# Moving the row-maximum stores into QO from the gpsimd queue to the scalar queue, placed by a new "nrows" item in the plan

A Trainium2 kernel in raw Bass, reviewed for correctness before it was run.

## The reference

~~~python
import numpy as np
import jax
import jax.numpy as jnp
def _softmax(x, axis=-1):
    return jax.nn.softmax(x, axis=axis)
def _gelu(x):
    return jax.nn.gelu(x, approximate=True)
def _silu(x):
    return jax.nn.silu(x)
def _sigmoid(x):
    return jax.nn.sigmoid(x)
def _layernorm(x, axis=-1, eps=1e-05):
    m = jnp.mean(x, axis=axis, keepdims=True)
    v = jnp.var(x, axis=axis, keepdims=True)
    return (x - m) / jnp.sqrt(v + eps)
def _scatter_add(tgt, idx, src, axis=0):
    return tgt.at[idx].add(src)
def _segment_sum(src, seg, n):
    return jax.ops.segment_sum(src, seg, n)
kernel_name = 'mk_adaln_d1_jaxref_r4_254cea'
def setup_inputs(seed: int=0):
    np.random.seed(seed)
    _w = jnp.asarray
    def _L0_attn_setup():
        import jax, jax.numpy as jnp
        import numpy as np
        D = 256
        H = 16
        HD = D // H
        B = 2
        T = 512
        def _apply_rotary(x, rope):
            x1, x2 = (x[..., ::2], x[..., 1::2])
            sin, cos = (rope[..., ::2], rope[..., 1::2])
            return jnp.concatenate([x1 * cos - x2 * sin, x1 * sin + x2 * cos], axis=-1)
        key = jax.random.key(seed)
        k0, k1, k2 = jax.random.split(key, 3)
        s = 1.0 / np.sqrt(D)
        return {'x': jax.random.normal(k0, (B, T, D), dtype=jnp.float32), 'qkv_w': jax.random.normal(k1, (D, 3 * D), dtype=jnp.float32) * s, 'qkv_b': jnp.zeros((3 * D,), dtype=jnp.float32), 'out_w': jax.random.normal(k2, (D, D), dtype=jnp.float32) * s, 'out_b': jnp.zeros((D,), dtype=jnp.float32)}
    _L0_attn_in = _L0_attn_setup()
    def _L0_ffn_setup():
        import jax, jax.numpy as jnp
        import numpy as np
        B, S, H = (1, 512, 256)
        E = 16
        I = 192
        TOPK = 4
        G = 4
        TOPK_G = 2
        SCALE = 2.5
        N_SHARED = 1
        def _route(x, gate_w, gate_bias):
            n = x.shape[0]
            logits = jnp.einsum('nh,eh->ne', x.astype(jnp.float32), gate_w)
            scores = jax.nn.sigmoid(logits)
            sb = scores + gate_bias
            gs = sb.reshape(n, G, E // G)
            group_scores = jnp.sum(jax.lax.top_k(gs, 2)[0], axis=-1)
            _, gidx = jax.lax.top_k(group_scores, TOPK_G)
            gmask = jnp.sum(jax.nn.one_hot(gidx, G, dtype=sb.dtype), axis=1)
            emask = jnp.repeat(gmask, E // G, axis=-1)
            masked = jnp.where(emask > 0, sb, -jnp.inf)
            _, tidx = jax.lax.top_k(masked, TOPK)
            w = jnp.take_along_axis(scores, tidx, axis=1)
            w = w / (jnp.sum(w, axis=-1, keepdims=True) + 1e-20)
            return (tidx, w * SCALE)
        key = jax.random.key(seed)
        ks = jax.random.split(key, 9)
        def rn(k, shape, scale=0.02):
            return jax.random.normal(k, shape, dtype=jnp.float32) * scale
        return dict(hidden_states=jax.random.normal(ks[0], (B, S, H), dtype=jnp.float32), gate_w=rn(ks[1], (E, H)), gate_bias=jax.random.normal(ks[2], (E,), dtype=jnp.float32) * 0.1, w1=rn(ks[3], (E, I, H)), w2=rn(ks[4], (E, H, I)), w3=rn(ks[5], (E, I, H)), ws1=rn(ks[6], (I * N_SHARED, H)), ws2=rn(ks[7], (H, I * N_SHARED)), ws3=rn(ks[8], (I * N_SHARED, H)))
    _L0_ffn_in = _L0_ffn_setup()
    _L0_c = _w((lambda *s: np.random.randn(*s).astype(np.float32) * 0.05)(4, 256))
    _L0_wmod = _w((lambda *s: np.random.randn(*s).astype(np.float32) * 0.05)(256, 6 * 256) * 256 ** (-0.5))
    _d = {'L0_attn_x': _L0_attn_in['x'], 'L0_attn_qkv_w': _L0_attn_in['qkv_w'], 'L0_attn_qkv_b': _L0_attn_in['qkv_b'], 'L0_attn_out_w': _L0_attn_in['out_w'], 'L0_attn_out_b': _L0_attn_in['out_b'], 'L0_ffn_gate_w': _L0_ffn_in['gate_w'], 'L0_ffn_gate_bias': _L0_ffn_in['gate_bias'], 'L0_ffn_w1': _L0_ffn_in['w1'], 'L0_ffn_w2': _L0_ffn_in['w2'], 'L0_ffn_w3': _L0_ffn_in['w3'], 'L0_ffn_ws1': _L0_ffn_in['ws1'], 'L0_ffn_ws2': _L0_ffn_in['ws2'], 'L0_ffn_ws3': _L0_ffn_in['ws3'], 'L0_c': _L0_c, 'L0_wmod': _L0_wmod}
    _x0 = _d['L0_attn_x']
    _d['L0_attn_x'] = jax.random.normal(jax.random.fold_in(jax.random.key(seed), 1), (4, 2048, 256), dtype=_x0.dtype)
    del _x0
    return _d
def reference(L0_attn_x, L0_attn_qkv_w, L0_attn_qkv_b, L0_attn_out_w, L0_attn_out_b, L0_ffn_gate_w, L0_ffn_gate_bias, L0_ffn_w1, L0_ffn_w2, L0_ffn_w3, L0_ffn_ws1, L0_ffn_ws2, L0_ffn_ws3, L0_c, L0_wmod):
    def _L0_attn_ref(x, qkv_w, qkv_b, out_w, out_b):
        import jax, jax.numpy as jnp
        import numpy as np
        D = 256
        H = 16
        HD = D // H
        B = 2
        T = 512
        def _apply_rotary(x, rope):
            x1, x2 = (x[..., ::2], x[..., 1::2])
            sin, cos = (rope[..., ::2], rope[..., 1::2])
            return jnp.concatenate([x1 * cos - x2 * sin, x1 * sin + x2 * cos], axis=-1)
        Bx, Tx, Dm = x.shape
        qkv = (x @ qkv_w + qkv_b).reshape(Bx, Tx, 3, H, HD).transpose(2, 0, 3, 1, 4)
        q, k, v = (qkv[0], qkv[1], qkv[2])
        inv_freq = 1.0 / 10000.0 ** (jnp.arange(0, HD, 2, dtype=jnp.float32) / HD)
        t = jnp.arange(Tx, dtype=jnp.float32)
        freqs = t[:, None] * inv_freq[None, :]
        rope = jnp.concatenate([jnp.sin(freqs), jnp.cos(freqs)], axis=-1)
        q = _apply_rotary(q, rope)
        k = _apply_rotary(k, rope)
        scale = HD ** (-0.5)
        scores = jnp.einsum('bhqd,bhkd->bhqk', q, k) * scale
        causal_mask = jnp.triu(jnp.ones((Tx, Tx), dtype=bool), 1)
        scores = jnp.where(causal_mask, -jnp.inf, scores)
        attn = jax.nn.softmax(scores, axis=-1)
        out = jnp.einsum('bhqk,bhkd->bhqd', attn, v)
        out = out.transpose(0, 2, 1, 3).reshape(Bx, Tx, Dm)
        return out @ out_w + out_b
    def _L0_ffn_ref(hidden_states, gate_w, gate_bias, w1, w2, w3, ws1, ws2, ws3):
        import jax, jax.numpy as jnp
        import numpy as np
        B, S, H = (1, 512, 256)
        E = 16
        I = 192
        TOPK = 4
        G = 4
        TOPK_G = 2
        SCALE = 2.5
        N_SHARED = 1
        def _route(x, gate_w, gate_bias):
            n = x.shape[0]
            logits = jnp.einsum('nh,eh->ne', x.astype(jnp.float32), gate_w)
            scores = jax.nn.sigmoid(logits)
            sb = scores + gate_bias
            gs = sb.reshape(n, G, E // G)
            group_scores = jnp.sum(jax.lax.top_k(gs, 2)[0], axis=-1)
            _, gidx = jax.lax.top_k(group_scores, TOPK_G)
            gmask = jnp.sum(jax.nn.one_hot(gidx, G, dtype=sb.dtype), axis=1)
            emask = jnp.repeat(gmask, E // G, axis=-1)
            masked = jnp.where(emask > 0, sb, -jnp.inf)
            _, tidx = jax.lax.top_k(masked, TOPK)
            w = jnp.take_along_axis(scores, tidx, axis=1)
            w = w / (jnp.sum(w, axis=-1, keepdims=True) + 1e-20)
            return (tidx, w * SCALE)
        b, s, h = hidden_states.shape
        x = hidden_states.reshape(-1, h)
        tidx, tw = _route(x, gate_w, gate_bias)
        n = x.shape[0]
        combine = jnp.zeros((n, E), x.dtype).at[jnp.arange(n)[:, None], tidx].add(tw)
        g = jnp.einsum('nh,eih->nei', x, w1)
        u = jnp.einsum('nh,eih->nei', x, w3)
        hact = jax.nn.silu(g) * u * combine[:, :, None]
        y = jnp.einsum('nei,ehi->nh', hact, w2)
        shared = jnp.einsum('ni,hi->nh', jax.nn.silu(x @ ws1.T) * (x @ ws3.T), ws2)
        return (y + shared).reshape(b, s, h)
    x = L0_attn_x
    mod = (_silu(L0_c) @ L0_wmod).reshape(L0_c.shape[0], 6, 1, -1)
    sa, ca, ga, sb, cb, gb = (mod[:, 0], mod[:, 1], mod[:, 2], mod[:, 3], mod[:, 4], mod[:, 5])
    ga = (2 * (ga >= 0) - 1) * jnp.maximum(jnp.abs(ga), 0.25)
    gb = (2 * (gb >= 0) - 1) * jnp.maximum(jnp.abs(gb), 0.25)
    h = _layernorm(x, axis=-1) * (1 + ca) + sa
    x = x + ga * _L0_attn_ref(h, L0_attn_qkv_w, L0_attn_qkv_b, L0_attn_out_w, L0_attn_out_b)
    h = _layernorm(x, axis=-1) * (1 + cb) + sb
    x = x + gb * _L0_ffn_ref(h, L0_ffn_gate_w, L0_ffn_gate_bias, L0_ffn_w1, L0_ffn_w2, L0_ffn_w3, L0_ffn_ws1, L0_ffn_ws2, L0_ffn_ws3)
    return x
_drawn_inputs = setup_inputs
def setup_inputs(seed=0):
    import zlib
    import numpy as np
    out = dict(_drawn_inputs(seed))
    spreads = {'L0_attn_qkv_b': (0.0, 0.306), 'L0_attn_out_b': (0.0, 0.34)}
    factors = {'L0_ffn_gate_w': 8.0,
     'L0_ffn_gate_bias': 8.0,
     'L0_ffn_w1': 8.0,
     'L0_ffn_w2': 8.0,
     'L0_ffn_w3': 8.0,
     'L0_ffn_ws1': 8.0,
     'L0_ffn_ws2': 8.0,
     'L0_ffn_ws3': 8.0}
    for name, (base, spread) in spreads.items():
        noise = np.random.default_rng([zlib.crc32(name.encode()), seed]).standard_normal(out[name].shape)
        drawn = base * np.exp(spread * noise) if base else spread * noise
        out[name] = jnp.asarray(drawn.astype(out[name].dtype))
    for name, factor in factors.items():
        out[name] = (out[name] * factor).astype(out[name].dtype)
    return out
~~~

## The kernel before

This version passed the check below.

Parts that the change does not touch are left out, as marked.

~~~python
from contextlib import ExitStack
import numpy as np
import concourse.bass as bass
from concourse import mybir
F32 = mybir.dt.float32
I32 = mybir.dt.int32
U32 = mybir.dt.uint32
BF16 = mybir.dt.bfloat16
ALU = mybir.AluOpType
ACT = mybir.ActivationFunctionType
AX = mybir.AxisListType
B, T, D, H, HD = 4, 2048, 256, 16, 16
N = B * T
NT = N // 128
E, I, G = 16, 192, 4
IH = I - 128
NE = E + 1
TOPK = 4
PARTS = 2
FIRST = (0, 32)
TILES = (32, 32)
MT = max(TILES)
NI = tuple(n * TOPK + E - 1 for n in TILES)
BIG = 1e30
EPS = 1e-5
XT, PT_, NP, XI, YG, RB, XQ, YO, OS = 3, 3, 9, 5, 3, 8, 6, 3, 3
OWN = 5
STEPS = [(c, kt) for c in range(4) for kt in range(4 * c + 4)]
W_PARTS = ((0, 3), (3, 6), (6, 9), (9, 12), (12, 15), (15, NE))
ROUTE_SLOTS = 167
LOADS = [(z, 64 * odd + row, odd, k, n) for odd in (0, 1)
         for z, row, k, n in ((0, 0, 0, 2), (0, 32, 0, 2), (1, 0, 0, 1), (1, 16, 0, 1), (1, 32, 1, 1), (1, 48, 1, 1))]
LOADS += [(z, 64 - 64 * odd + row, odd, k, 1) for odd in (0, 1) for z, row, k in ((0, 0, 2), (0, 16, 0), (1, 0, 0), (1, 16, 2))]
NL = len(LOADS)
class Arena:
    def __init__(self, nc, at, end=None):
        self.nc, self.at, self.end = nc, at, end
    def __call__(self, name, shape, dt):
        size = (int(np.prod(shape[1:])) * (2 if dt == BF16 else 4) + 31) // 32 * 32
        assert self.end is None or self.at + size <= self.end, name
        t = self.nc.alloc_sbuf_tensor_at(name, shape, dt, offset=self.at)
        self.at += size
        return t
class Sems(dict):
    def __init__(self, nc, ctx):
        self.nc, self.ctx = nc, ctx
    def __missing__(self, name):
        self[name] = self.ctx.enter_context(self.nc.semaphore(name))
# ... lines 49 to 54 left out
            self.eng.wait_ge(sem, value)
            self.seen[sem.num] = value
class Order:
    def __init__(self):
        self.items, self.nth = [], {}
    def __call__(self, name, *at):
        seen = self.nth.setdefault(name, {})
        seen[at] = len(seen) + 1
        self.items.append((name, *at))
    def n(self, name, *at):
        return self.nth[name][at]
    def has(self, name, *at):
        return at in self.nth.get(name, {})
class Units:
    def __init__(self):
        self.count, self.names, self.bank, self.before = 0, [], {}, {}
        self.banks = [1, 7]
    def __call__(self, *item):
        n = len(self.banks)
        self.bank[item] = self.banks[self.count % n]
        self.before[item] = self.names[self.count - n] if self.count >= n else None
        self.names.append(item)
        self.count += 1
def max_items(g):
    for p in (0, 1):
        for t in range(16):
            for kc in range(t // 4 + 1):
                for j in (2 * p, 2 * p + 1):
                    yield ("max", g, j, t, kc)
def plan():
    o, u = Order(), Units()
    u(("bank1",))
    u(("bank7",))
    def unit(name, *at):
        if name in ("max", "nturn", "o_proj", "o_turn", "o_logits", "cnt"):
            u(name, *at)
        o(name, *at)
    for c in range(XT):
        o("x", c)
    o("norm", 0)
    o("mod")
    o("rows", 0)
    o("x", XT)
    o("turn", 0, 0)
    o("norm", 1)
    o("turn", 0, 1)
    o("gates")
    early, filled = [], 0
    total = None
    def maximum(item):
        unit(*item)
        g, j, t, kc = item[1:]
        if (j % 2, t, kc) == (1, 15, 3):
            o("neg", g, j // 2)
            turns.append([3, ("nturn", g, j // 2)])
        else:
            for x in list(turns):
                x[0] -= 1
                if x[0] == 0:
                    turns.remove(x)
                    unit(*x[1])
    turns = []
    def between(c, k):
        if c + 1 < 16:
            if k == 0:
                o("rows", c + 1)
                if c + 1 + XT < 16:
                    o("x", c + 1 + XT)
            if k == 1:
                o("turn", c + 1, 0)
            if k == 3 and c + 2 < 16:
                o("norm", c + 2)
            if k == 3:
                o("turn", c + 1, 1)
        if k == 0 and c > 0:
            o("hi", c - 1)
        if k == 4 and c > 1:
            o("lo", c - 2)
    def fill(c):
        nonlocal filled
        if c >= 8:
            filled += 1
            while len(early) > total - total * filled // 96:
                maximum(early.pop(0))
    for c in range(16):
        for z in (0, 1):
            for m in (2 * z, 2 * z + 1):
                for f in (0, 1):
                    o("qk", c, m, f)
                    fill(c)
                between(c, 4 * z + m % 2)
            for half in (0, 1):
                o("rot", c, z, half)
                if half == 0:
                    between(c, 4 * z + 2)
            for i in (2 * z, 2 * z + 1):
                o("v", c, i)
                fill(c)
            o("vb", c, z)
            between(c, 4 * z + 3)
        o("vstore", c)
        if c == 5:
            for part in range(NL):
                o("loadg", 0, part)
            o("loadv", 0)
            early.extend(max_items(0))
            total = len(early)
    o("hi", 15)
    o("lo", 14)
    o("lo", 15)
    while early:
        maximum(early.pop(0))
    while turns:
        unit(*turns.pop(0)[1])
    o("attend")
    u.banks = [4, 5, 6]
    late = []
    def tick():
        for x in list(late):
            x[0] -= 1
            if x[0] <= 0:
                late.remove(x)
                for item in x[1]:
                    o(*item)
    def project(b):
        stages = ("o_load", "o_proj", "o_x1", "o_stat", "o_h2", "o_turn", "o_logits")
        for it in range(16 + len(stages) - 1):
            for d in reversed(range(len(stages))):
                if 0 <= it - d < 16:
                    while stages[d] == "o_proj" and not o.has("pack", b, 3, (it - d) // 4):
                        yield
                    unit(stages[d], b, it - d)
                    yield
    def route(p):
        o("route0", p)
        while not o.has("o_logits", (FIRST[p] + TILES[p] - 1) // 16, 15):
            yield
        o("sge", p)
        for k in range(ROUTE_SLOTS):
            if k in (81, 82):
                unit("cnt", p, k - 81)
            o("route", p, k)
            yield
    def scatter(p):
        o("zero", p)
        yield
        o("hs", p, 0)
        o("hs", p, 1)
# ... lines 203 to 224 left out
    def values(g, i):
        c, kt = STEPS[i]
        o("pv", g, i)
        if kt == 4 * c + 3:
            o("oc", g // 4, g % 4, c)
            late.append([6, [("inv", g // 4, g % 4, c)]])
            late.append([10, [("on", g // 4, g % 4, c)]])
            late.append([11, [("pack", g // 4, g % 4, c)]])
    part0 = chain(route(0), scatter(0))
    proj = [project(b) for b in range(4)]
    for part in range(NL):
        o("loadg", 1, part)
    mu = [item for g in range(1, 16) for item in max_items(g)]
# ... lines 238 to 253 left out
    for n, (g, i) in enumerate(order):
        if i == 0:
            pumps = []
            if g % 4 in (0, 1) and g > 3:
                pumps.append([proj[g // 4 - 1], 0.0, 2.5])
            if g % 4 == 3:
                pumps.append([proj[g // 4], -8.0, 2])
            if g >= 8:
                pumps.append([part0, 0.0, 0.7 if g == 12 else 1.7 if g > 12 else 1.4])
        want = min(len(mu), max(160 * max(0, n - 10) // 26, 0) if n < 37 else 160 + 4 * (n - 36))
        quota = (want - done) // 2 * 2
        at = done
        ahead = order[n + 1] if n + 1 < len(order) else None
        if len(pend) == 2:
            values(*pend.pop(0))
        maxima(at + (quota + 2) // 4)
        o("sa", g, i, 3)
        o("sa", g, i, 2)
        maxima(at + quota // 2)
        if ahead:
            o("sa", *ahead, 0)
            o("sa", *ahead, 1)
        o("sb", g, i, 3)
        o("sb", g, i, 2)
        o("exp", g, i, 1)
        if i >= 2:
            pumped(pumps)
        maxima(at + quota // 2 + (quota + 2) // 4)
        if ahead:
            o("sb", *ahead, 0)
            o("sb", *ahead, 1)
        maxima(at + quota)
        if ahead:
            o("exp", *ahead, 0)
        if i == 38:
            flat_turns()
        pend.append((g, i))
        tick()
        part = (i - 12 if g == 0 else i - 4)
        if g < 14 and 0 <= part < NL:
            o("loadg", g + 2, part)
        if i == 8 and g < 15:
            o("loadv", g + 1)
        if g == 15 and 9 <= i < 27 and i % 3 == 0:
            o("w13", (i - 9) // 3)
        if i == 39 and g % 4 == 1 and g > 3:
            drain(proj[g // 4 - 1])
    drain(part0)
    for n in range(2):
        o("jload", n)
    while pend:
        values(*pend.pop(0))
    o("w2")
    u.banks = [6, 7]
    o("experts")
    def collect(p):
        for t in (0, 1):
            o("yg", p, t)
            o("xload", FIRST[p] + t)
        for t in range(TILES[p]):
            if t + 2 < TILES[p]:
                o("yg", p, t + 2)
                o("xload", FIRST[p] + t + 2)
            yield
            while p > 0 and not o.has("fin", t):
                yield
            o("first", p, t)
            for j in range(1, TOPK):
# ... lines 322 to 375 left out
def program(nc, x, wqk, wv, bqk, bv, wo, ob, gw, gbias, w13, w2, cT, wmod, ropec, ropes, consts, fconst, out):
    def scratch(name, shape, dt=F32):
        return nc.dram_tensor(name, shape, dt, kind="Internal").ap()
# ... lines 379 to 387 left out
    with ExitStack() as ctx:
        s = Sems(nc, ctx)
        PB = ctx.enter_context(nc.psum_tensor("PB", [128, 8, 512], F32))
        A = Arena(nc, (int(nc.sbuf_base) + 31) // 32 * 32)
# ... lines 392 to 399 left out
        nm = A("nm", [128, 4, 16], F32)
        nh = A("nh", [32, 2, 2, 128], BF16)
        nh_end = A.at
        L = A("L", [128, NT, 16], F32)
# ... lines 404 to 409 left out
        FC = MT + NI[0] + 1 + 1 + 2 * E
# ... lines 411 to 434 left out
        QO = A("QO", [128, 3, 4, T], BF16)
        ko_at = A.at
        KO = A("KO", [128, 3, 4, T], BF16)
        v_at = A.at
        V = A("V", [128, 2, 16, 68], F32)
        P = A("P", [128, NP, 2, 512], F32)
        ON = A("ON", [128, 2, T], F32)
# ... lines 442 to 445 left out
        def A_(name, shape, dt, pools=pools):
            size = (int(np.prod(shape[1:])) * (2 if dt == BF16 else 4) + 31) // 32 * 32
            pool = next(p for p in [*pools, *late_pools] if p.at + size <= p.end)
            return pool(name, shape, dt)
        pt = [A_(f"pt{w}", [128, 3, 4, 512], BF16, late_pools) for w in range(PT_)]
        vst = A_("vst", [128, 2, 4, 4, 68], F32, late_pools)
# ... lines 452 to 487 left out
        GB = A("GB", [128, 4, 256], F32)
        assert A.at <= ko_at
        A.at = ko_at + w_end + 5 * 256 * 4
        W2.append(A("W21", [128, NE, 256], F32))
        assert A.at <= v_at
        A.at = v_at
# ... lines 494 to 518 left out
        def pbuf_before(g, i, p):
            k = 2 * (40 * g + i) + p - NP
            return None if k < 0 else (k // 2 // 40, k // 2 % 40)
        def cut(g, i, p):
            return o.n("cut", g, i, p)
# ... lines 524 to 543 left out
        for name, *at in o.items:
# ... lines 545 to 547 left out
            if name == "lo":
                c = at[0]
                n_w[c % PT_] += 12 * 16
                w_done[c] = n_w[c % PT_]
                on = "v" if c < OWN or c > 13 else "g"
                n_lo[on] += 1
                lo_done[c] = (s[f"lo_{on}"], n_lo[on])
# ... lines 555 to 632 left out
        def _(sync):
# ... lines 634 to 641 left out
            for name, *at in o.items:
# ... lines 643 to 676 left out
                elif name == "loadg":
# ... lines 678 to 685 left out
                    sync.dma_start((QO, KO)[z][row:row + 16 * n, k3, odd:4:2, :],
                                   parts_d[b, h0 + odd:h0 + 4:2, z, k:k + n].rearrange("h k d t -> (k d) h t")
                                   ).then_inc(s[f"l_g{k3}"], 16)
                elif name == "loadv":
                    (g,) = at
# ... lines 691 to 696 left out
                elif name == "attend":
# ... lines 698 to 702 left out
                    for p in (0, 1):
                        q.wait_ge(s[f"w_nm{p}"], 64)
                    q.wait_ge(s["nl"], 2)
                    q.wait_ge(s["hT"], 32)
                    q.wait_ge(s["obB"], 1)
# ... lines 708 to 785 left out
                elif name == "jload":
                    (n,) = at
                    kind, p, i = jobs[n]
                    q.wait_ge(s["pv"], pv_last[14 if n < 3 else 15])
                    if n >= XQ:
                        q.wait_ge(s["jt"], n - XQ + 1)
# ... lines 792 to 825 left out
        def _(pe):
# ... lines 827 to 840 left out
            for name, *at in o.items:
# ... lines 842 to 893 left out
                elif name == "attend":
                    q.wait_ge(s["rot"], 64)
                    q.wait_ge(s["vb"], 32)
                    q.wait_ge(s["hT"], 32)
                    q.wait_ge(s["nl"], 2)
                    q.wait_ge(s["mx"], max_n(0, 3))
                    q.wait_ge(s["p0"], 1)
                elif name == "max":
                    g, j, t, kc = at
                    k3, n = (g + 2) % 3, min(512, 128 * (t + 1) - 512 * kc)
                    bank = u.bank[item]
                    q.wait_ge(s[f"l_g{k3}"], 16 * NL * (g // 3 + 1))
                    if item in freed:
                        q.wait_ge(*freed[item])
# ... lines 908 to 915 left out
                elif name == "nturn":
# ... lines 917 to 919 left out
                    pe.transpose(PB[0:32, u.bank[item], 0:128], nm[:, 2 * p:2 * p + 2, :].rearrange("q j t -> q (j t)"),
                                 ident[:, :]).then_inc(s["nturn"], 1)
                elif name == "sa":
                    g, i, j = at
# ... lines 924 to 927 left out
                    rows = slice(64 * (j % 2), 64 * (j % 2) + 64)
                    q.wait_ge(s[f"l_g{k3}"], 16 * NL * (g // 3 + 1))
                    if o.n("exp", g, i, p) > 2:
                        q.wait_ge(s["exp"], o.n("exp", g, i, p) - 2)
                    pe.matmul(PB[:, j, 0:n], KO[rows, k3, j, 128 * kt:128 * kt + 128], QO[rows, k3, j, q0:q0 + n],
                              start=True, stop=False).then_inc(s["sa"], 1)
                elif name == "sb":
                    g, i, j = at
# ... lines 936 to 940 left out
                    q.wait_ge(s["sa"], o.n("sa", g, i, j))
                    q.wait_ge(s[f"w_nm{p}"], 64 * (g + 1))
                    if g:
                        q.wait_ge(s["l_att"], 112)
                    pe.matmul(PB[:, j, 0:n], KO[rows, k3, j, 128 * kt:128 * kt + 128], QO[rows, k3, j, q0:q0 + n],
                              start=False, stop=True).then_inc(s["st"], 1)
                elif name == "pv":
                    g, i = at
# ... lines 949 to 1000 left out
                elif name == "cnt":
# ... lines 1002 to 1008 left out
                    pe.matmul(PB[:, u.bank[item], 0:512], (onesb, utri)[m][:, :], Rselb[:, :, :].rearrange("p t e -> p (t e)"),
                              start=True, stop=True).then_inc(s["cnt"], 1)
                elif name == "jin":
                    (n,) = at
# ... lines 1013 to 1037 left out
                elif name == "jdown":
# ... lines 1039 to 1044 left out
                    else:
                        for wait in done_before:
                            q.wait_ge(*wait)
                    q.wait_ge(s["p0"], 3 if kind == "x" else 3 + 2 * B)
                    for f in (0, 1):
                        w = W2[f][:, expert(n), :] if kind == "x" else W2S[f][:, i // 16, :]
# ... lines 1051 to 1053 left out
        def _(dve):
# ... lines 1055 to 1242 left out
            for name, *at in o.items:
# ... lines 1244 to 1255 left out
                elif name == "mod":
# ... lines 1257 to 1259 left out
                    dve.tensor_scalar(mT[:, 2:4, :], mT[:, 2:4, :], 1.0, None, ALU.add).then_inc(s["c_m"], 1)
                elif name == "rows":
                    (c,) = at
                    z = c % 2
# ... lines 1264 to 1289 left out
                elif name == "rot":
                    c, z, half = at
                    tok = (c % 4) * 512
                    C, S = rC[:, tok:tok + 512], rS[:, tok:tok + 512]
# ... lines 1294 to 1315 left out
                elif name == "neg":
                    g, p = at
                    q.wait_ge(s["mx"], max_n(g, 2 * p + 1))
                    dve.tensor_reduce(nm[:, 2 * p:2 * p + 2, :].rearrange("q j t -> q (j t)"),
                                      mx[:, 2 * p:2 * p + 2].rearrange("q j t k -> q (j t) k"), AX.X, ALU.max,
                                      negate=True).then_inc(s["nm"], 1)
                elif name == "nturn":
                    g, p = at
                    bank, n = u.bank[item], o.n(*item)
                    q.wait_ge(s["nturn"], n)
                    if g:
                        q.wait_ge(s[f"w_nm{p}"], 64 * g)
                    dve.tensor_copy(nh[:, p, 0, :], PB[0:32, bank, 0:128]).then_inc(s["nh"], 1)
                    q.wait_ge(s["nh"], n)
                    dve.tensor_tensor(nh[:, p, 1, :], PB[0:32, bank, 0:128], nh[:, p, 0, :], ALU.subtract).then_inc(s["nl"], 1)
                elif name == "attend":
                    q.wait_ge(s["mx"], max_n(0, 3))
                    q.wait_ge(s["nl"], 2)
                    q.wait_ge(s["rsum"], 64)
                    q.wait_ge(s["vb"], 32)
# ... lines 1336 to 1399 left out
                elif name == "comb":
                    p, t, j = at
                    i, k, n = FIRST[p] + t, t % YG, o.n(*item)
                    if j == 1:
                        q.wait_ge(s["c0"], o.n("first", p, t))
                    else:
                        q.wait_ge(s["cb"], n - 1)
                    dve.scalar_tensor_tensor(out=acc[:, t, :], in0=yg[:, k, j, :], scalar=wts[:, i, j:j + 1], in1=acc[:, t, :],
# ... lines 1408 to 1427 left out
                elif name == "jdown" and at[0] >= NI[0]:
# ... lines 1429 to 1433 left out
                    if kind == "x":
                        dve.tensor_copy(yo[k], PB[:, bank, 0:256]).then_inc(s["yo"], 1)
                    else:
                        q.wait_ge(s["res"], o.n("res", p, i - FIRST[p]))
                        dve.tensor_tensor(yo[k], PB[:, bank, 0:256], acc[:, i - FIRST[p], :], ALU.add).then_inc(s["yo"], 1)
        @block.scalar
        def _(act):
            q = Once(act)
            act_regs = [act.alloc_register(f"weights{j}") for j in range(2 * RB)]
            of = {}
            q.wait_ge(s["l_mod"], 32)
            act.activation(ce[:, :, :], cT_s[:, :, :], ACT.Exp, scale=-1.0).then_inc(s["c_exp"], 1)
            for name, *at in o.items:
                item = (name, *at)
                if name == "turn":
# ... lines 1449 to 1452 left out
                    if c >= 2:
                        q.wait_ge(s["v"], 2 * c - 2)
                    act.activation(hT[:, z, f, :], PB[:, 0, :], ACT.Identity, bias=mT[:, f, b:b + 1],
                                   scale=mT[:, 2 + f, b:b + 1]).then_inc(s["hT"], 1)
                elif name == "vb":
# ... lines 1458 to 1461 left out
                        q.wait_ge(s[f"w_v{c % 2}"], 16 * (c // 2))
                    for i in (2 * z, 2 * z + 1):
                        ins = act.activation(vst[:, c % 2, :, i, :].rearrange("p g (h d) -> p g h d", d=17)[:, :, :, 0:16],
                                             PB[:, 6, 256 * (i % 2):256 * (i % 2) + 256].rearrange("p (g h d) -> p g h d", g=4, d=16),
                                             ACT.Copy)
                    ins.then_inc(s["vb"], 1)
                elif name == "hi":
                    (c,) = at
                    w = c % PT_
                    q.wait_ge(s["rsum"], 4 * c + 4)
                    if c >= PT_:
                        q.wait_ge(s[f"w_p{w}"], w_done[c - PT_])
                    act.activation(pt[w][:, 0], r[:, c % 2], ACT.Copy).then_inc(s["p_hi"], 1)
                elif name == "lo":
                    (c,) = at
                    q.wait_ge(s["p_rest"], c + 1)
                    act.activation(pt[c % PT_][:, 1], pe_[:, c % 2], ACT.Copy).then_inc(s["p_mid"], 1)
                elif name == "attend":
                    q.wait_ge(s["rsum"], 64)
                    q.wait_ge(s["rot"], 64)
                    q.wait_ge(s["xn"], 16)
                    q.wait_ge(s["qk"], 64)
                    q.wait_ge(s["lo_v"], n_lo["v"])
                    q.wait_ge(s["lo_g"], n_lo["g"])
                    q.wait_ge(s["w_mod"], 16)
                elif name == "exp":
                    g, i, p = at
                    n, c0 = nb(i)
                    q.wait_ge(s["st"], 2 * o.n(*item))
                    before = pbuf_before(g, i, p)
                    if before is not None:
                        q.wait_ge(s["pv"], o.n("pv", *before))
                    act.activation(P[:, pbuf(g, i, p), :, 0:n], PB[:, 2 * p:2 * p + 2, 0:n], ACT.Exp, scale=0.25).then_inc(s["exp"], 1)
                elif name == "oc":
                    b, gi, c = at
                    n = 4 * (4 * b + gi) + c
                    q.wait_ge(s["pv"], o.n("pv", 4 * b + gi, STEPS.index((c, 4 * c + 3))))
                    if n >= OS:
                        q.wait_ge(*packed[n - OS])
                    act.activation(osb[:, n % OS], PB[:, 7, :], ACT.Copy).then_inc(s["oc"], 1)
                elif name == "o_turn":
                    b, t = at
                    i = 16 * b + t
                    q.wait_ge(s["o_turn"], i + 1)
                    if i:
                        q.wait_ge(s["logits"], i)
                    act.activation(lT[:, :, :], PB[:, u.bank[item], 0:256].rearrange("p (f q) -> p f q", f=2),
                                   ACT.Copy).then_inc(s["lT"], 1)
                elif name == "sge":
                    (p,) = at
                    q.wait_ge(s["L"], FIRST[p] + TILES[p])
                    if p:
                        q.wait_ge(s["w_t0"], 16)
                        q.wait_ge(s["w_z0"], 16 * E)
                        for k in range(3):
                            q.wait_ge(s[f"w_s0{k}"], s_last[0, k])
                    act.activation(Rsg[:, 0:TILES[p], :], L[:, FIRST[p]:FIRST[p] + TILES[p], :], ACT.Exp, scale=-1.0).then_inc(s["sge"], 1)
                elif name == "w2":
                    q.wait_ge(s["exp"], 1280)
                    for lo, hi in ((0, 6), (6, 12), (12, NE)):
                        for f in (0, 1):
                            act.dma_start(W2[f][0:(128, IH)[f], lo:hi], w2[128 * f:128 * f + (128, IH)[f], lo:hi]).then_inc(s["l_ew2"], 16)
                elif name == "first":
                    p, t = at
                    i, k = FIRST[p] + t, t % YG
                    q.wait_ge(s[f"l_yg{k}"], yg_done[p, t])
                    q.wait_ge(s["routed"], p + 1)
                    if p:
                        q.wait_ge(s["yo"], sum(NI) + t + 1)
                    else:
                        q.wait_ge(s["proj"], 64)
                    act.activation(acc[:, t, :], yg[:, k, 0, :], ACT.Identity, scale=wts[:, i, 0:1]).then_inc(s["c0"], 1)
                elif name == "jdown" and at[0] < NI[0]:
                    (n,) = at
                    k = n % YO
                    q.wait_ge(s["dn"], n + 1)
                    if n >= YO:
                        q.wait_ge(*y_last[n - YO])
                    else:
                        q.wait_ge(s["nm"], 32)
                    act.activation(yo[k], PB[:, 4 + n % 2, 0:256], ACT.Copy).then_inc(s["yo"], 1)
                elif name == "jw":
                    (n,) = at
# ... lines 1545 to 1547 left out
                    if n >= 2:
                        q.wait_ge(s["gu"], n - 1)
                    else:
                        q.wait_ge(s["pv"], pv_last[15])
                    if (p, i) not in of:
                        m, half = min(RB, NI[p] + 1 - i), i // RB % 2 * RB
                        act.load(act_regs[half:half + m], tile_e[p][:, i:i + m])
                        for j in range(m):
                            of[p, i + j] = act.snap(act_regs[half + j], min_val=0, max_val=E)
                    act.activation(ws[:, k], W13[:, :, bass.ds(of[p, i], 1), :].rearrange("p f o c -> p f (o c)"), ACT.Copy).then_inc(s["ws"], 1)
                elif name == "jin":
                    (n,) = at
                    k = n % 2
                    q.wait_ge(s["jt"], n + 1)
                    if n >= 2:
                        q.wait_ge(s["gu"], n - 1)
                    act.activation(xT[:, k], PB[:, k, 0:256].rearrange("p (f q) -> p f q", f=2), ACT.Copy).then_inc(s["xT"], 1)
                elif name == "jgate":
                    (n,) = at
                    k = n % 2
                    q.wait_ge(s["gu"], n + 1)
                    if n >= 2:
                        q.wait_ge(s["ha"], n - 1)
                    else:
                        q.wait_ge(s["pv"], pv_last[15])
                    act.activation(sl[:, k], PB[:, 2 + k, 0:256], ACT.Silu).then_inc(s["sl"], 1)
        @block.gpsimd
        def _(pool):
            q = Once(pool)
            pool.memset(vst[:, :, :, :, :], 1.0).then_inc(s["c_p"], 1)
            q.wait_ge(s["c_p"], 1)
            pool.memset(KO[96:98, 2, 0:4:2, :], 1.0).then_inc(s["c_p"], 1)
            pool.memset(KO[32:34, 2, 1:4:2, :], 1.0).then_inc(s["c_p"], 1)
            q.wait_ge(s["c_p"], 3)
            for name, *at in o.items:
                item = (name, *at)
                if name == "norm":
                    (c,) = at
                    z = c % 2
                    q.wait_ge(s["ln"], 9 * c + 9)
                    q.wait_ge(s["c_k"], 5)
                    pool.tensor_tensor(rstd[:, z, :], ve[:, z, :], mhalf[:, :], ALU.pow).then_inc(s["rs"], 1)
                elif name == "gates":
                    q.wait_ge(s["l_o"], 48)
                    pool.tensor_copy(bvB[:, :, :], bv_s[:, :].unsqueeze(2).broadcast_to([128, 2, 128])).then_inc(s["bvB"], 1)
                elif name == "rot":
                    c, z, half = at
                    q.wait_ge(s["rot"], 4 * c + 2 * z + half + 1)
                    if c >= 2:
                        q.wait_ge(s["p_rest"], c - 1)
                    pool.tensor_tensor(r[:, c % 2, 2 * z + half, :], ta[:, half], tb[:, half],
                                       (ALU.subtract, ALU.add)[half]).then_inc(s["rsum"], 1)
                elif name == "hi":
                    (c,) = at
                    q.wait_ge(s["p_hi"], c + 1)
                    q.wait_ge(s["rsum"], 4 * c + 4)
                    if c >= 2:
                        q.wait_ge(*lo_done[c - 2])
                    pool.tensor_tensor(pe_[:, c % 2], r[:, c % 2], pt[c % PT_][:, 0], ALU.subtract).then_inc(s["p_rest"], 1)
                elif name == "lo" and not (at[0] < OWN or at[0] > 13):
                    (c,) = at
                    w = c % PT_
                    q.wait_ge(s["p_mid"], c + 1)
                    pool.tensor_tensor(pt[w][:, 2], pe_[:, c % 2], pt[w][:, 1], ALU.subtract).then_inc(s["lo_g"], 1)
                elif name == "nturn":
                    g, p = at
                    k3 = (g + 2) % 3
                    q.wait_ge(s["nl"], o.n(*item))
                    q.wait_ge(s[f"l_g{k3}"], 16 * NL * (g // 3 + 1))
                    for j in (0, 1):
                        for k in (0, 1):
                            row = (96, 32)[j] + k
                            pool.dma_start(QO[row:row + 1, k3, 2 * p + j, :].rearrange("o (t q) -> o t q", q=128),
                                           nh[16 * j:16 * j + 16, p, k, :]).then_inc(s[f"w_nm{p}"], 16)
                elif name == "attend":
                    q.wait_ge(s["rot"], 64)
                    q.wait_ge(s["hT"], 32)
                    q.wait_ge(s["vb"], 32)
                    q.wait_ge(s["p_mid"], 16)
                    q.wait_ge(s["lo_v"], n_lo["v"])
                    q.wait_ge(s["lo_g"], n_lo["g"])
                    q.wait_ge(s["rsum"], 64)
                    q.wait_ge(s["w_mod"], 16)
                elif name == "route0" and at[0] == 0:
                    pool.memset(onesb[:, :], 1.0).then_inc(s["utri"], 1)
                    q.wait_ge(s["utri"], 1)
                    pool.affine_select(out=utri[:, :], in_=onesb[:, :], compare_op=ALU.is_gt, fill=0.0, base=0, pattern=[[1, 128]],
                                       channel_multiplier=-1).then_inc(s["utri"], 1)
                elif name == "exp" and diag(at[1]):
                    g, i, p = at
                    k = pbuf(g, i, p)
                    q.wait_ge(s["exp"], o.n(*item))
                    pool.affine_select(out=P[:, k, :, 0:128], in_=P[:, k, :, 0:128], compare_op=ALU.is_ge, fill=0.0, base=0,
                                       pattern=[[0, 2], [1, 128]], channel_multiplier=-1).then_inc(s["cut"], 1)
                elif name == "on":
                    b, gi, c = at
                    n = 4 * (4 * b + gi) + c
                    q.wait_ge(s["oc"], n + 1)
                    q.wait_ge(s[f"l_rd{n % 2}"], 64 * (n // 2 + 1))
                    pool.tensor_tensor(osb[:, n % OS], osb[:, n % OS], rden[:, n % 2], ALU.mult).then_inc(s["on"], 1)
                elif name == "o_x1":
                    b, t = at
                    i = 16 * b + t
                    q.wait_ge(s["xo"], i + 1)
                    q.wait_ge(s["l_mods"], 32 * (b + 1))
                    pool.tensor_tensor(xo[:, i % 2], xo[:, i % 2], gaB[:, :], ALU.mult).then_inc(s["xg"], 1)
                    q.wait_ge(s["xg"], i + 1)
                    q.wait_ge(s[f"l_xi{i % XI}"], rows_done["l_xi", i])
                    pool.tensor_tensor(xin[:, i % XI], xo[:, i % 2], xin[:, i % XI], ALU.add).then_inc(s["x1"], 1)
                elif name == "o_stat":
                    b, t = at
# ... lines 1659 to 1661 left out
                    if i >= 2:
                        q.wait_ge(s["xn2"], i - 1)
                    pool.tensor_tensor(rsf[:, k:k + 1], vef[:, k:k + 1], mhalf[:, 0:1], ALU.pow).then_inc(s["rs2"], 1)
                elif name == "o_h2":
                    b, t = at
                    i = 16 * b + t
                    q.wait_ge(s["xn2"], i + 1)
                    q.wait_ge(s["l_mods"], 32 * (b + 1))
                    pool.tensor_tensor(h2t[:, i % 3], h2t[:, i % 3], modB[:, 1], ALU.mult).then_inc(s["md2"], 1)
                    q.wait_ge(s["md2"], i + 1)
                    pool.tensor_tensor(h2t[:, i % 3], h2t[:, i % 3], modB[:, 0], ALU.add).then_inc(s["h2"], 1)
                elif name == "zero":
                    (p,) = at
                    q.wait_ge(s["routed"], p + 1)
                    pool.memset(zr, 0.0).then_inc(s["zr"], 1)
                elif name == "zpad":
                    p, z = at
                    q.wait_ge(s["zr"], p + 1)
                    q.wait_ge(s[f"w_t{p}"], 16)
                    pool.indirect_dma_start(xg_d[p][:, :], bass.IndirectOffsetOnAxis(zidu[:, p, z:z + 1], 0), zr,
                                            None).then_inc(s[f"w_z{p}"], 16)
                elif name == "scat":
# ... lines 1684 to 1686 left out
                    q.wait_ge(s[f"l_hs{k}"], hs_done[p, t])
                    pool.indirect_dma_start(xg_d[p][:, :], bass.IndirectOffsetOnAxis(sidu[:, i, j:j + 1], 0), hs[k],
                                            None).then_inc(s[f"w_s{p}{k}"], 16)
                elif name == "yg":
# ... lines 1691 to 1699 left out
                    for j in range(TOPK):
                        pool.indirect_dma_start(yg[:, k, j, :], None, y_d[p][:, :],
                                                bass.IndirectOffsetOnAxis(sidu[:, i, j:j + 1], 0)).then_inc(s[f"l_yg{k}"], 16)
def tables():
# ... lines 1704 to 1718 left out
    return np.ascontiguousarray(np.tile(c, (16, 1))), np.ascontiguousarray(np.tile(s, (16, 1))), cons, fcon
def kernel(L0_attn_x, L0_attn_qkv_w, L0_attn_qkv_b, L0_attn_out_w, L0_attn_out_b, L0_ffn_gate_w, L0_ffn_gate_bias,
# ... lines 1721 to 1752 left out
    }
    nc = bacc.Bacc("TRN2", target_bir_lowering=False, num_devices=1)
    args = {n: nc.dram_tensor(f"in_{n}", v.shape, mybir.dt.from_np(v.dtype), kind="ExternalInput").ap()
            for n, v in arrays.items()}
    args["out"] = nc.dram_tensor("out_0", (N, D), F32, kind="ExternalOutput").ap()
# ... lines 1758 to 1761 left out
~~~

## The change

The four small DMAs that copy each pair's negated row maxima from `nh` into the spare rows of `QO` leave the gpsimd queue and are issued from the scalar queue. A new plan item, `nrows`, is queued whenever an `nturn` is emitted. Before attention it is released at the next `send_rows()`. During attention it is held one step longer, so that the scalar engine has exponentials to run while the transpose and the hi/lo split finish, and gpsimd is freed from descriptor work.

~~~diff
--- before.py
+++ after.py
@@ -84,9 +84,12 @@
 def plan():
     o, u = Order(), Units()
     u(("bank1",))
     u(("bank7",))
+    rows, attending = [], False
     def unit(name, *at):
+        if name == "nturn":
+            rows.append([1 if attending else 0, ("nrows", *at)])
         if name in ("max", "nturn", "o_proj", "o_turn", "o_logits", "cnt"):
             u(name, *at)
         o(name, *at)
     for c in range(XT):
@@ -113,8 +116,14 @@
                 if x[0] == 0:
                     turns.remove(x)
                     unit(*x[1])
     turns = []
+    def send_rows():
+        for x in list(rows):
+            x[0] -= 1
+            if x[0] < 0:
+                rows.remove(x)
+                o(*x[1])
     def between(c, k):
         if c + 1 < 16:
             if k == 0:
                 o("rows", c + 1)
@@ -142,8 +151,9 @@
                 for f in (0, 1):
                     o("qk", c, m, f)
                     fill(c)
                 between(c, 4 * z + m % 2)
+                send_rows()
             for half in (0, 1):
                 o("rot", c, z, half)
                 if half == 0:
                     between(c, 4 * z + 2)
@@ -165,8 +175,10 @@
     while early:
         maximum(early.pop(0))
     while turns:
         unit(*turns.pop(0)[1])
+    send_rows()
+    attending = True
     o("attend")
     u.banks = [4, 5, 6]
     late = []
     def tick():
@@ -284,8 +296,9 @@
             o("sb", *ahead, 1)
         maxima(at + quota)
         if ahead:
             o("exp", *ahead, 0)
+        send_rows()
         if i == 38:
             flat_turns()
         pend.append((g, i))
         tick()
@@ -1491,8 +1504,18 @@
                     before = pbuf_before(g, i, p)
                     if before is not None:
                         q.wait_ge(s["pv"], o.n("pv", *before))
                     act.activation(P[:, pbuf(g, i, p), :, 0:n], PB[:, 2 * p:2 * p + 2, 0:n], ACT.Exp, scale=0.25).then_inc(s["exp"], 1)
+                elif name == "nrows":
+                    g, p = at
+                    k3 = (g + 2) % 3
+                    q.wait_ge(s["nl"], o.n("nturn", g, p))
+                    q.wait_ge(s[f"l_g{k3}"], 16 * NL * (g // 3 + 1))
+                    for j in (0, 1):
+                        for k in (0, 1):
+                            row = (96, 32)[j] + k
+                            act.dma_start(QO[row:row + 1, k3, 2 * p + j, :].rearrange("o (t q) -> o t q", q=128),
+                                          nh[16 * j:16 * j + 16, p, k, :]).then_inc(s[f"w_nm{p}"], 16)
                 elif name == "oc":
                     b, gi, c = at
                     n = 4 * (4 * b + gi) + c
                     q.wait_ge(s["pv"], o.n("pv", 4 * b + gi, STEPS.index((c, 4 * c + 3))))
@@ -1608,18 +1631,8 @@
                     (c,) = at
                     w = c % PT_
                     q.wait_ge(s["p_mid"], c + 1)
                     pool.tensor_tensor(pt[w][:, 2], pe_[:, c % 2], pt[w][:, 1], ALU.subtract).then_inc(s["lo_g"], 1)
-                elif name == "nturn":
-                    g, p = at
-                    k3 = (g + 2) % 3
-                    q.wait_ge(s["nl"], o.n(*item))
-                    q.wait_ge(s[f"l_g{k3}"], 16 * NL * (g // 3 + 1))
-                    for j in (0, 1):
-                        for k in (0, 1):
-                            row = (96, 32)[j] + k
-                            pool.dma_start(QO[row:row + 1, k3, 2 * p + j, :].rearrange("o (t q) -> o t q", q=128),
-                                           nh[16 * j:16 * j + 16, p, k, :]).then_inc(s[f"w_nm{p}"], 16)
                 elif name == "attend":
                     q.wait_ge(s["rot"], 64)
                     q.wait_ge(s["hT"], 32)
                     q.wait_ge(s["vb"], 32)
~~~

## The check

The check is the build for the chip, then a run in the instruction-level simulator with its race detector on. The run must end, and the outputs must be finite and agree with the reference within bounds. The ways it can end:

A. it passes
B. a data race: two accesses to the same memory (SBUF, PSUM or DRAM) that nothing orders, a PSUM bank conflict among them
C. a semaphore race: a wait that different increments can meet, or an increment or clear that is not ordered with a wait and can change what the wait sees
D. deadlock or hang: instructions wait on each other for ever, whether the build finds the cycle, the simulator stops, or the run times out
E. NaN or inf turns up in an output or on the way
F. wrong values: finite, but they differ from the reference by more than the check allows
G. a read of memory that was never written or still holds another tile's data, or an access out of bounds
H. the build refuses the kernel: no space, an operand or instruction that the hardware rules do not allow, or a check of the builder such as low-precision accumulation
I. the chip stops the program with an error

## The review, before the run

Each engine walks `o.items` in order. A wait is therefore safe only if whatever satisfies it is not itself held behind that wait.

**nh.** DVE writes it and the scalar-queue DMAs read it. `q.wait_ge(s["nl"], o.n("nturn", g, p))` orders write before read. DVE's `q.wait_ge(s[f"w_nm{p}"], 64 * g)` orders read before the next write. Safe.

**QO rows 96, 97, 32, 33.** They are written after `l_g{k3}` reaches `16 * NL * (g // 3 + 1)`, the same wait as before. PE reads them in `sb` after `64 * (g + 1)`. For the heads concerned (96 and 97 for even j, 32 and 33 for odd j) the `LOADS` rows do not cover them. Safe.

**w_nm counts.** There are four DMAs of 16 per (g, p), which gives 64 per group. Group g+1 cannot issue until DVE has seen all of group g, so increments of two groups never mix. Safe.

**DMA form.** It is bf16 to bf16 with no cast or accumulate, and the scalar engine already issues DMAs in `w2`. Shapes are unchanged.

**Before attention.** The count starts at 0, so the first `send_rows()` emits the item. The call after `while turns` places the last `nrows` of group 0 before `attend`, where sync waits for 64. Safe.

**During attention.** The new hazard is that the scalar engine now feeds a wait it also depends on. `exp(g,i,p)` waits for `st`, `st` comes from `sb`, and `sb` waits for `w_nm{p}`. So `nrows(g,p)` must precede `exp(g,0,p)` in the plan. The count starts at 1, so an item goes out at the second `send_rows()` after its `nturn`.

Groups 1 to 14, p=1:
- Each group has 160 maxima, and `want` reaches 160 at n=36 and grows by 4 per step. The last maximum of group g+1 therefore falls at i=36 of group g.
- The countdown of 3 is used up by the next group's maxima at i=37, so `nturn` is emitted there.
- `send_rows()` takes the count to 0 at i=37 and emits at i=38.
- The first `sb` of group g+1 comes at i=39. Safe.
- From group 2 on, p=0 finishes about twenty steps earlier; in group 1, about thirteen.

Group 15, p=1:
- `mu` holds 15 × 160 = 2400 items, and `want` reaches 2400 at n=596, which is (14, 36). No maxima follow, so the countdown stays at 3.
- The only visible thing that can emit `nturn(15,1)` is `if i == 38: flat_turns()`. Its body is not shown, but for every earlier group `turns` is already empty there, so this flush exists for exactly this item.
- That call stands after `send_rows()` in the same step.
- The new entry therefore starts at 1 after step 38's call has passed. Step (14, 39) takes it to 0. Step (15, 0) takes it to −1 and emits it at the end of that step.

Step (15, 0) has by then emitted `sb(15,0,3)`, `sb(15,0,2)`, `exp(15,0,1)` and the ahead `exp(15,1,0)`. The resulting cycle:
- PE stops at `sb(15,0,3)`, waiting for `w_nm1 >= 64 * 16 = 1024`. Groups 0 to 14 have supplied 960.
- The scalar engine stops at `exp(15,0,1)`, waiting for the `st` increments of those two `sb` matmuls.
- The DMAs that would supply the missing 64 are in `nrows(15,1)`, later in the scalar engine's own stream.

The old gpsimd branch ran at the `nturn` item itself and did not wait for this exponential, so the one-step delay did not exist.

The place that deserves least trust is the order of `send_rows()` and `flat_turns()` at step (14, 38), together with the initial count of 1. The remaining doubt is the hidden body of `flat_turns` and `maxima`. If the turn were emitted before step 38's `send_rows()`, the kernel would be sound.

No numerics change, and no new uninitialised read appears.

Chances: A 6%, B 2%, C 1%, D 88%, E 0.5%, F 1%, G 0.5%, H 0.5%, I 0.5%.

Forecast: D

## The result

The version deadlocked.

~~~text
DeadlockException: Deadlock detected!
simulate(): machine quiescent with 25 timeline(s) still parked — deadlock:
  core 0 I-2074: parked on SemWait { wait: SyncWait { sync_type: semaphore, id: 113, ant_name: Some("oc"), wait_mode: sem_ge_imm, wait_value: Some(60), wait_reg: None }, receive_overhead_ns: 0 }
  core 0 I-23603: parked on DeviceAcquire { device: Engine { engine: PE, component: WAIT_STAGE }, role: OTHER, parts: DeviceParts { mask: 65535, mode: 0 } }
  core 0 I-23603: parked on SemWait { wait: SyncWait { sync_type: semaphore, id: 135, ant_name: Some("w_nm1"), wait_mode: sem_ge_imm, wait_value: Some(1024), wait_reg: None }, receive_overhead_ns: 29 }
  core 0 I-23605: parked on DeviceAcquire { device: Engine { engine: PE, component: WAIT_STAGE }, role: OTHER, parts: DeviceParts { mask: 65535, mode: 0 } }
  core 0 I-23607: parked on DeviceAcquire { device: Engine { engine: PE, component: WAIT_STAGE }, role: OTHER, parts: DeviceParts { mask: 65535, mode: 0 } }
  core 0 I-23609: parked on DeviceAcquire { device: Engine { engine: PE, component: WAIT_STAGE }, role: OTHER, parts: DeviceParts { mask: 65535, mode: 0 } }
  core 0 I-23611: parked on DeviceAcquire { device: Engine { engine: PE, component: WAIT_STAGE }, role: OTHER, parts: DeviceParts { mask: 65535, mode: 0 } }
  core 0 I-39790: parked on SemWait { wait: SyncWait { sync_type: semaphore, id: 145, ant_name: Some("l_d1"), wait_mode: sem_ge_imm, wait_value: Some(480), wait_reg: None }, receive_overhead_ns: 11 }
  core 0 I-46554: parked on SemWait { wait: SyncWait { sync_type: semaphore, id: 214, ant_name: Some("st"), wait_mode: sem_ge_imm, wait_value: Some(2404), wait_reg: None }, receive_overhead_ns: 4 }
  core 0 I-54186: parked on SemWait { wait: SyncWait { sync_type: semaphore, id: 215, ant_name: Some("exp"), wait_mode: sem_ge_imm, wait_value: Some(1202), wait_reg: None }, receive_overhead_ns: 35 }
  core 0 I-54188: parked on DeviceAcquire { device: Engine { engine: Pool, component: WAIT_STAGE }, role: OTHER, parts: DeviceParts { mask: 65535, mode: 0 } }
  core 0 I-54190: parked on DeviceAcquire { device: Engine { engine: Pool, component: WAIT_STAGE }, role: OTHER, parts: DeviceParts { mask: 65535, mode: 0 } }
  core 0 I-54192: parked on DeviceAcquire { device: Engine { engine: Pool, component: WAIT_STAGE }, role: OTHER, parts: DeviceParts { mask: 65535, mode: 0 } }
  core 0 I-54194: parked on DeviceAcquire { device: Engine { engine: Pool, component: WAIT_STAGE }, role: OTHER, parts: DeviceParts { mask: 65535, mode: 0 } }
[cut]
~~~

## The repair

A later version passed the same check. Against the failing version:

~~~diff
--- before.py
+++ after.py
@@ -294,18 +294,20 @@
         if ahead:
             o("sb", *ahead, 0)
             o("sb", *ahead, 1)
         maxima(at + quota)
         if ahead:
             o("exp", *ahead, 0)
         send_rows()
         if i == 38:
             flat_turns()
+            send_rows()
+            send_rows()
         pend.append((g, i))
         tick()
         part = (i - 12 if g == 0 else i - 4)
         if g < 14 and 0 <= part < NL:
             o("loadg", g + 2, part)
         if i == 8 and g < 15:
             o("loadv", g + 1)
         if g == 15 and 9 <= i < 27 and i % 3 == 0:
             o("w13", (i - 9) // 3)
~~~

## Why

**Plan order.** Each engine walks `o.items` in order, so what matters is where `nrows(15, 1)` stands.

`max_items` yields 160 items per group, so `mu` holds 15 × 160 = 2400. `want` is 160 at n = 36 and then `160 + 4 * (n - 36)`. It reaches 2400 at n = 596, which is step (14, 36). The last maximum of (15, 1) emits `neg` and sets `turns` to 3. No maximum follows, so the countdown cannot run.

The one visible call that can still emit `nturn(15, 1)` is `if i == 38: flat_turns()`, at n = 598. It stands after that step's `send_rows()`. Its body is left out, but the result and the repair both fit that reading.

The new entry starts at 1, because `rows.append([1 if attending else 0, ("nrows", *at)])` runs with `attending` true. The `send_rows()` of n = 599 takes it to 0. The `send_rows()` of n = 600, step (15, 0), takes it to −1 and emits it.

Step (15, 0) therefore has this order: `sb(15,0,3)`, `sb(15,0,2)`, `exp(15,0,1)`, the two `sb` of the next step, `exp(15,1,0)`, and only then `nrows(15,1)`.

**Who waits for whom.**
- PE, at `sb(15,0,3)`, waits on `q.wait_ge(s[f"w_nm{p}"], 64 * (g + 1))`, which is 64 × 16 = 1024. Groups 0 to 14 supply 960. This is the `w_nm1` wait for 1024.
- The scalar engine, at `exp(15,0,1)`, waits on `q.wait_ge(s["st"], 2 * o.n(*item))`. The code waits for 1280 exponentials in all. The loop emits 640 with p = 1 and 639 ahead with p = 0, so one precedes it. Step n thus emits ordinals 2n + 2 and 2n + 3. At n = 600 the first is 1202, and 2 × 1202 = 2404, the printed `st` wait.
- The missing 64 increments come from the four DMAs of `nrows(15,1)`, later in the scalar stream. That closes the cycle.

The Pool wait on `exp` for 1202 follows from it: it is the `affine_select` behind the same exponential. The `oc` wait for 60 does too, because `oc` number 60 belongs to group 14, c = 3. `values(14, 39)` emits it at n = 601, behind the stuck point. The `l_d1` waiter is in lines left out, and the message is cut.

Before the change, gpsimd issued these DMAs at the `nturn` item at n = 598. It had no `exp(15,0,1)` ahead of it.

**The repair.** It adds two `send_rows()` calls directly after `flat_turns()`. The first takes the entry from 1 to 0, and the second emits `nrows(15,1)` inside step (14, 38). That is two steps before `exp(15,0,1)`. The scalar engine then waits only for `nl` and `l_g2`, whose producers come earlier in the plan. This removes the cycle rather than hiding it, and the version passed.

In other groups the countdown ends at i = 37, so the ordinary call at i = 38 already emits and the added calls find nothing. The repair has no unrelated lines.

By the same count, one added call would do, or moving `flat_turns()` above `send_rows()`. Either would emit at the end of (14, 39). Both are not run. The cost of losing the one-step gap for this item is not shown.

## On a chip

The cycle is made of ordinary semaphore waits, and the Trainium skill's page on debugging hangs lists unsatisfiable waits among the causes of a hang, so a hang is to be expected on a chip as well. This assumes that the scalar stream does not issue the later DMAs while the exponential ahead of them still waits, which nothing shown settles for hardware.

## The review in hindsight

The review named the cycle and chose the right letter. The deciding step was to treat the last group apart from the others: "`mu` holds 15 × 160 = 2400 items, and `want` reaches 2400 at n=596, which is (14, 36). No maxima follow, so the countdown stays at 3." It then compared the place of `flat_turns()` with that of `send_rows()` in the same step and counted the entry from 1 to −1. Its forecast of `w_nm1 >= 64 * 16 = 1024` matches the message.

One step was loose. "The first `sb` of group g+1 comes at i=39" is true of the group, but the matmuls issued there are those of p = 0, whose j = 0 and 1 go ahead. For p = 1 the first `sb` is j = 3 at (g+1, 0), so the ordinary groups have one more step of margin than stated. The conclusion does not change, but this margin shows that a single added `send_rows()` would already suffice by count.

## What to carry to other kernels

When a DMA issue moves to another engine's queue, list what that engine waits for ahead of the new place. If any of those waits depends on the DMA, the new place must come before it. When the move adds a countdown, run the countdown for the last trip separately, because the events that drive it in other trips may have ended and a flush may stand on the wrong side of the step that counts.
